# A change to a kernel

A Trainium2 kernel in Tile for eight cores. Each change is traced through the code before it is run; then its result is given, and at the end why.

## The inputs

From the reference program:

~~~python
kernel_name = 'mk_seq_preln_d2_jaxref_r8_026ea9'
~~~

The reference program's inputs, by name, type and shape, before any split over the cores:

~~~text
L0_attn_x: bfloat16 [2, 1024, 128]
L0_attn_W_Q: bfloat16 [16, 64, 128]
L0_attn_b_Q: bfloat16 [16, 64]
L0_attn_W_K: bfloat16 [16, 64, 128]
L0_attn_b_K: bfloat16 [16, 64]
L0_attn_W_V: bfloat16 [16, 64, 128]
L0_attn_b_V: bfloat16 [16, 64]
L0_attn_W_O: bfloat16 [16, 128, 64]
L0_attn_b_O: bfloat16 [128]
L0_ffn_wg_red: bfloat16 [16, 128]
L0_ffn_wg: bfloat16 [8, 16]
L0_ffn_w1: bfloat16 [8, 128, 512]
L0_ffn_b1: bfloat16 [8, 512]
L0_ffn_w2: bfloat16 [8, 512, 128]
L0_ffn_b2: bfloat16 [8, 128]
L1_attn_fc1_w: bfloat16 [128, 128]
L1_attn_fc1_b: bfloat16 [128]
L1_attn_in_proj_w: bfloat16 [512, 128]
L1_attn_conv_w: bfloat16 [256, 4]
L1_attn_conv_b: bfloat16 [256]
L1_attn_x_proj_w: bfloat16 [40, 256]
L1_attn_dt_proj_w: bfloat16 [256, 8]
L1_attn_dt_proj_b: bfloat16 [256]
L1_attn_A_log: bfloat16 [256, 16]
L1_attn_D: bfloat16 [256]
L1_attn_out_proj_w: bfloat16 [128, 256]
L1_attn_fc2_w: bfloat16 [128, 128]
L1_attn_fc2_b: bfloat16 [128]
L1_ffn_gate_w: bfloat16 [8, 128]
L1_ffn_gate_b: bfloat16 [8]
L1_ffn_rms_w: bfloat16 [8]
L1_ffn_w1: bfloat16 [8, 128, 256]
L1_ffn_b1: bfloat16 [8, 256]
L1_ffn_w2: bfloat16 [8, 256, 128]
L1_ffn_b2: bfloat16 [8, 128]
~~~

## The kernel

This version passes the check below. Parts that the changes do not touch are left out, as marked.

~~~python
import ml_dtypes
import numpy as np
import concourse.bass as bass
from concourse import mybir
BF = mybir.dt.bfloat16
F32 = mybir.dt.float32
I32 = mybir.dt.int32
AF = mybir.ActivationFunctionType
ALU = mybir.AluOpType
AX = mybir.AxisListType
ET = mybir.EngineType
G8 = [list(range(8))]
M_LIM = 6.25
C_LIM = 200.0
def input_shard_spec():
    q4 = ("core_b", "hbm")
    return {
        "L0_attn_x": ("core_a", None, None),
        "L1_attn_dt_proj_w": (q4, None),
        "L1_attn_dt_proj_b": (q4,),
        "L1_attn_A_log": (q4, None),
        "L1_attn_D": (q4,),
    }
def _consts():
    bf = ml_dtypes.bfloat16
    ident = np.eye(128, dtype=np.float32)
    sel = np.zeros((64, 8, 8, 16), np.float32)
    for cc in range(64):
        sel[cc, cc // 8, cc % 8, :] = 1.0
    red = np.ascontiguousarray(sel.transpose(2, 3, 1, 0)).reshape(128, 8 * 64)
# ... lines 31 to 38 left out
    return dict(
        ident=ident.astype(bf), identf=ident, sel=sel2.astype(bf), red=red.astype(bf),
        hmask=np.repeat(np.eye(4, dtype=np.float32), 32, 0).astype(bf),
        ineg=ineg.astype(bf), blk=blk.astype(bf),
    )
def kernel(tc, ins, outs):
    nc = tc.nc
    V, S, P, T, SP = nc.vector, nc.scalar, nc.gpsimd, nc.tensor, nc.sync
    I = {k.replace("L0_", "a_").replace("L1_", "b_"): v[(slice(None),) * len(v.shape)] for k, v in ins.items()}
    cst = {k: nc.inline_tensor(v, name="k_" + k) for k, v in _consts().items()}
    with (
        tc.sbuf_pool(name="w", bufs=1) as W,
        tc.sbuf_pool(name="wk", bufs=2) as K,
        tc.psum_pool(name="ps", bufs=2) as PS,
        nc.allow_non_contiguous_dma(reason="small weight layouts"),
        nc.allow_low_precision(reason="bf16 matmul operands"),
        tc.manual_schedule(engines={ET.PE, ET.DVE, ET.Activation, ET.Pool}),
    ):
        def big(name="big", dt=F32):
            return PS.tile([128, 1024], dt, tag="big", bufs=2, name=name)
        def acc(name="acc"):
            return PS.tile([128, 512], F32, tag="acc", bufs=1, name=name)
        def sm(name="sm", dt=F32):
            return PS.tile([128, 512 if dt == F32 else 1024], dt, tag="sm", bufs=3, name=name)
        def wt(shape, dt, name):
            return W.tile(shape, dt, name=name)
        ones = wt([128, 128], BF, "ones")
        V.memset(ones[:], 1.0)
        def warm(n):
            wp = sm("warm")
            for _ in range(n):
                T.matmul(wp[:].rearrange("p (a b) -> p a b", a=4), lhsT=ones[:], rhs=ones[:].unsqueeze(1).to_broadcast([128, 4, 128]), start=True, stop=True)
        apid = S.partition_id()
        xb = wt([128, 2, 128], BF, "xb")
        for i in range(2):
            own = S.snap((apid % 4) * 256 + i * 128)
            S.dma_start(out=xb[:, i, :], in_=I["a_attn_x"][0, bass.ds(own, 128), :])
        xs_ = [wt([128, 2, 128], BF, f"xs{j}") for j in range(4)]
        def load_x(j):
            SP.dma_start(out=xs_[j][:], in_=I["a_attn_x"][0, j * 256 : j * 256 + 256, :].rearrange("(p i) d -> p i d", p=128))
        load_x(0)
# ... lines 80 to 88 left out
        P.dma_start(out=bq[:], in_=I["a_attn_b_Q"].rearrange("(a h) (k two) -> a (h k) two", a=4, two=2))
# ... lines 90 to 95 left out
        P.dma_start(out=hmask[:], in_=cst["hmask"][:, :])
# ... lines 97 to 156 left out
        sel = wt([128, 8, 128], BF, "sel")
# ... lines 158 to 160 left out
        red = wt([128, 8, 64], BF, "red")
# ... lines 162 to 182 left out
        eps = wt([128, 1], F32, "eps")
# ... lines 184 to 195 left out
        yz = wt([64, 2, 1024], BF, "yz")
# ... lines 197 to 200 left out
        vb = V.snap(vpid // 4)
# ... lines 202 to 206 left out
        def stats(src, n, name):
            st = K.tile([128, n, 6], F32, name=name + "st", tag=f"lnst{n}")
            mv = K.tile([128, n, 2], F32, name=name + "mv", tag=f"lnmv{n}", bufs=4)
            for i in range(n):
                V.bn_stats(out=st[:, i, :], in_=src[i])
            for i in range(n):
                V.bn_aggr(out=mv[:, i, :], in_=st[:, i, :])
            return mv
        def rstd_act(mv, n, name):
            rs = K.tile([128, n], F32, name=name + "rs", tag=f"lnrs{n}", bufs=4)
            S.activation(out=rs[:], in_=mv[:, :, 1], func=AF.Ln, bias=eps[:])
            S.activation(out=rs[:], in_=rs[:], func=AF.Exp, scale=-0.5)
            return rs
        def rstd(v, n, name, e=1e-5):
            rs = K.tile([128, n], F32, name=name + "rp", tag=f"lnrp{n}", bufs=4)
            P.tensor_scalar(out=rs[:], in0=v, scalar1=e, scalar2=None, op0=ALU.add)
            P.tensor_tensor(out=rs[:], in0=rs[:], in1=mhalf[:, 0:n], op=ALU.pow)
            return rs
        def run(*lists):
            lists = [list(x) for x in lists]
            while any(lists):
                for x in lists:
                    if x:
                        x.pop(0)()
        def apply(dst, src, mv, rs, i):
            V.tensor_scalar(out=dst, in0=src, scalar1=mv[:, i, 0:1], scalar2=rs[:, i : i + 1], op0=ALU.subtract, op1=ALU.mult)
        xnT = [wt([128, 256], BF, f"xnT{j}") for j in range(4)]
        xnTo = wt([128, 256], BF, "xnTo")
        M = wt([128, 16, 128], BF, "M")
        cb = wt([128, 16], F32, "cb")
        def make_m():
            mps = [big("mp"), big("mp")]
            for a in range(4):
                for two in range(2):
                    for h in range(4):
                        r = slice(32 * h, 32 * h + 32)
                        c = slice(two * 128, two * 128 + 128)
                        o = (h % 2) * 512 + a * 128
                        T.matmul(mps[h // 2][:, o : o + 128], lhsT=wq[r, a, c], rhs=wk[r, a, c], start=(two == 0), stop=(two == 1),
                                 tile_position=(32 * h, 0), skip_group_check=True)
            return mps
        def evac_m(mps, a0, a1):
            for g in range(2):
                S.copy(M[:].rearrange("p (a h) d -> p h a d", h=4)[:, 2 * g : 2 * g + 2, a0:a1],
                       mps[g][:].rearrange("p (h a d) -> p h a d", h=2, a=4)[:, :, a0:a1])
        def ln1_apply(xn, src, mv, rs, i):
            V.tensor_scalar(out=xn[:, i, :], in0=src[:, i, :], scalar1=mv[0], scalar2=mv[1], op0=ALU.subtract, op1=ALU.mult)
        class Ln1:
            def __init__(self, src, dst, name):
                self.src, self.dst, self.name = src, dst, name
                self.xn = wt([128, 2, 128], BF, name + "xn")
            def stats(self, i=None):
                r = range(2) if i is None else (i,)
                mv = stats([self.src[:, k, :] for k in r], len(r), self.name)
                if i != 1:
                    self.rs = [None, None]
                    self.mv = [None, None]
                for n, k in enumerate(r):
                    self.mv[k] = mv[:, n, 0:1]
                return mv
            def rstd(self, mv, fast=True, i=None):
                n = 2 if i is None else 1
                rs = rstd_act(mv, n, self.name) if fast else rstd(mv[:, :, 1], n, self.name)
                for m, k in enumerate(range(2) if i is None else (i,)):
                    self.rs[k] = rs[:, m : m + 1]
            def apply(self, i=None):
                for k in range(2) if i is None else (i,):
                    V.tensor_scalar(out=self.xn[:, k, :], in0=self.src[:, k, :], scalar1=self.mv[k], scalar2=self.rs[k],
                                    op0=ALU.subtract, op1=ALU.mult)
            def tr(self, i=None):
                self.tp = sm("tp", BF)
                for k in range(2) if i is None else (i,):
                    T.transpose(self.tp[:, k * 128 : k * 128 + 128], self.xn[:, k, :], ident[:])
            def copy(self, eng, i=None):
                c = slice(0, 256) if i is None else slice(i * 128, i * 128 + 128)
                (S.copy if eng is S else V.tensor_copy)(self.dst[:, c], self.tp[:, c])
        Yall = wt([128, 32, 128], BF, "Yall")
        def make_y(i):
            qh, hq = i // 4, i % 4
            yp = sm("yp")
            for h in range(4):
                T.matmul(yp[:, h * 128 : h * 128 + 128], lhsT=M[:, 4 * hq + h, :], rhs=xnTo[:, qh * 128 : qh * 128 + 128], start=True, stop=True)
            V.tensor_add(Yall[:, 4 * i : 4 * i + 4, :], yp[:].rearrange("p (h q) -> p h q", h=4), cb[:, 4 * hq : 4 * hq + 4].unsqueeze(2).to_broadcast([128, 4, 128]))
        wvT = wt([128, 1024], BF, "wvT")
        def make_v(it):
            hq, sp = it // 4, it % 4
            vp = sm("vp")
            for i in range(2):
                T.matmul(vp[:, i * 256 : i * 256 + 256], lhsT=xnT[sp][:, i * 128 : i * 128 + 128],
                         rhs=wvT[:, hq * 256 : hq * 256 + 256], start=True, stop=True)
            V.tensor_copy(vaug[:, 2 * sp : 2 * sp + 2, 4 * hq : 4 * hq + 4, 0:64], vp[:].rearrange("p (i h k) -> p i h k", i=2, h=4))
# ... lines 298 to 304 left out
        xno.rstd(mo, i=0)
# ... lines 306 to 316 left out
        V.tensor_tensor(out=bqb[:], in0=bqT[:].unsqueeze(3).to_broadcast([128, 2, 4, 4]), in1=hmask[:].unsqueeze(1).unsqueeze(1).to_broadcast([128, 2, 4, 4]), op=ALU.mult)
        xn1[0].copy(V)
        wp = acc("wvp")
        wp = wp[:].bitcast(BF)
# ... lines 321 to 344 left out
        def flag_a():
            for a in range(2):
                m = K.tile([128, 8, 128], F32, name="msq", tag="dA", bufs=4)
                P.tensor_mul(m[:], M[:, 8 * a : 8 * a + 8, :], M[:, 8 * a : 8 * a + 8, :])
                msq.append(m)
        def flag_b(a):
            V.reduce_sum(fs[:, 4 * a : 4 * a + 4], msq[a // 2][:, 4 * (a % 2) : 4 * (a % 2) + 4, :], axis=AX.X)
        def flag_c():
            V.tensor_scalar_mul(fs[:, 0:16], fs[:, 0:16], 1.0 / M_LIM)
            V.scalar_tensor_tensor(out=fs[:, 16:32], in0=cb[:], scalar=1.0 / C_LIM, in1=cb[:], op0=ALU.mult, op1=ALU.mult)
        def flag_d():
            fp = sm("fp")
            T.matmul(fp[0:1, 0:32], lhsT=onesf[:], rhs=fs[:], start=True, stop=True)
            fm = wt([1, 1], F32, "fm")
            V.reduce_max(fm[:], fp[0:1, 0:32], axis=AX.X)
            V.tensor_scalar(out=flg[:], in0=fm[:], scalar1=1.0, scalar2=None, op0=ALU.is_gt)
# ... lines 361 to 363 left out
        def prep_wo(i):
            wp = sm("wop", BF)
            for a in range(4):
                T.transpose(wp[:, a * 128 : a * 128 + 128], wo[:, 8 * i + 2 * a : 8 * i + 2 * a + 2, :].rearrange("p h k -> p (h k)"), ident[:])
            if i == 0:
                T.transpose(wp[:, 512:520], bv[:], ident[0:8, 0:8])
            V.tensor_copy(woT[:, 4 * i : 4 * i + 4].rearrange("p a d -> p (a d)"), wp[:, 0:512])
            if i == 0:
                V.tensor_copy(bvT[:], wp[:, 512:520])
        ccol = wt([128, 1], BF, "ccol")
        def prep_crow_a():
            cp = sm("cp")
            for a in range(8):
                T.matmul(cp[:, 0:1], lhsT=woT[:, a, :], rhs=bvT[:, a : a + 1], start=(a == 0), stop=(a == 7))
            V.tensor_copy(ccol[:], cp[:, 0:1])
        def prep_crow_b():
            cp = sm("cpr")
            T.matmul(cp[0:1, 0:128], lhsT=ccol[:], rhs=ident[:], start=True, stop=False)
            T.matmul(cp[0:1, 0:128], lhsT=ones[0:1, 0:1], rhs=bo[:], start=False, stop=True)
            V.tensor_copy(crow[:], cp[0:1, 0:128])
# ... lines 384 to 386 left out
        def prep_gate_a():
            V.tensor_copy(wgf[:], wg[:])
            wgsq = wt([8, 16], F32, "wgsq")
            V.tensor_mul(wgsq[:], wgf[:], wgf[:])
            V.reduce_sum(wgn[:], wgsq[:], axis=AX.X)
        def prep_gate_s():
            P.tensor_scalar(out=wgn[:], in0=wgn[:], scalar1=1e-8, scalar2=None, op0=ALU.max)
            P.tensor_tensor(out=wgn[:], in0=wgn[:], in1=mhalf[0:8, 0:1], op=ALU.pow)
        wgrf = wt([16, 128], F32, "wgrf")
        wguT = wt([16, 8], F32, "wguT")
        def prep_gate_b():
            V.tensor_scalar_mul(wgf[:], wgf[:], wgn[:])
            V.tensor_copy(wgrf[:], wgr[:])
        def prep_gate_c():
            gp = sm("gp")
            T.transpose(gp[0:16, 0:8], wgf[:], identf[0:8, 0:8])
            V.tensor_copy(wguT[:], gp[0:16, 0:8])
        def prep_gate_d():
            gp = sm("gp2")
            T.matmul(gp[:, 0:8], lhsT=wgrf[:], rhs=wguT[:], start=True, stop=True)
            V.tensor_copy(WgT[:], gp[:, 0:8])
# ... lines 408 to 415 left out
        def prep_conv_a():
            V.tensor_copy(f1b5[:, 0:4], fc1b[:].to_broadcast([128, 4]))
            mp = sm("inpT", BF)
            for ct in range(2):
                T.transpose(mp[:, ct * 128 : ct * 128 + 128], inpx[:, ct, :], ident[:])
            T.transpose(mp[:, 256:320], inpz[:], ident[0:64, 0:64])
            V.tensor_copy(inpT[:], mp[:, 0:256])
            V.tensor_copy(zT[:], mp[:, 256:320])
        def prep_conv_b():
            mp = sm("WxTp")
            T.matmul(mp[:, 0:256], lhsT=fc1[:], rhs=inpT[:], start=True, stop=True)
            T.matmul(mp[:, 256:320], lhsT=fc1[:], rhs=zT[:], start=True, stop=True)
            for n in range(2):
                T.matmul(mp[64 * n : 64 * n + 64, 320:321], lhsT=zT[:], rhs=fc1b[:], start=True, stop=True)
            V.tensor_copy(Wx0[:], mp[:, 0:256])
            V.tensor_copy(WzT[:], mp[:, 256:320])
            V.tensor_copy(bz[:], mp[:, 320:321])
        def prep_conv_c():
            cv = cwb[:].rearrange("p c w -> p w c")
            V.tensor_mul(WxT[:, :, 64:320], Wx0[:].unsqueeze(1).to_broadcast([128, 4, 256]), cv)
            V.tensor_copy(WxT[:, :, 0:64], WxT[:, :, 256:320])
        def prep_conv_d0():
            mp = sm("bLp")
            T.matmul(mp[0:5, 0:256], lhsT=f1b5[:], rhs=inpT[:], start=True, stop=False)
            T.matmul(mp[0:5, 0:256], lhsT=e4[:], rhs=convb[:], start=False, stop=True)
            return mp
        def prep_conv_d(mp):
            V.tensor_mul(biasL[:, 64:320], mp[0:5, 0:256], cw5[:])
            V.tensor_mul(biasL[:, 0:64], mp[0:5, 192:256], cw5[:, 192:256])
        def prep_conv_e():
            mp = sm("bTp")
            for n in range(2):
                for ct in range(2):
                    c0 = (64 if n == 0 else 0) + ct * 128
                    T.matmul(mp[:, 2 * n + ct : 2 * n + ct + 1], lhsT=biasL[0:5, c0 : c0 + 128], rhs=ineg[:, 3:4], start=True, stop=True)
            V.tensor_copy(biasT[:], mp[:, 0:4])
# ... lines 452 to 455 left out
        def vcol(v):
            return (64 if v < 2 else 0) + (v % 2) * 128
        dtwT = wt([8, 64], BF, "dtwT")
        def prep_xp():
            mp = sm("xpT", BF)
            for v in range(4):
                T.transpose(mp[:, v * 40 : v * 40 + 40], xpw[:, vcol(v) : vcol(v) + 128], ident[0:40, 0:40])
            V.tensor_copy(xpTs[:].rearrange("p a b -> p (a b)"), mp[:, 0:160])
            mp = sm("dtwTp", BF)
            T.transpose(mp[0:8, 0:64], dtw[:], ident[0:64, 0:64])
            V.tensor_copy(dtwT[:], mp[0:8, 0:64])
        def prep_bc():
            for v in range(4):
                P.tensor_copy(Bl[:, v], xpTs[:, v, 8:24].unsqueeze(1).to_broadcast([128, 8, 16]))
                P.tensor_copy(Cl[:, v], xpTs[:, v, 24:40].unsqueeze(1).to_broadcast([128, 8, 16]))
        def prep_dt():
            mp = sm("dtp")
            for v in range(4):
                T.matmul(mp[:, v * 64 : v * 64 + 64], lhsT=xpw[0:8, vcol(v) : vcol(v) + 128], rhs=dtwT[:], start=True, stop=True)
            V.tensor_copy(WdT[:].rearrange("p a b -> p (a b)"), mp[:, 0:256])
        Asel = wt([128, 8, 128], BF, "Asel")
        Aex = wt([128, 16], F32, "Aex")
        diagD = wt([128, 64], BF, "diagD")
        def prep_A():
            S.activation(out=Aex[:], in_=alog[:], func=AF.Exp)
            dD = wt([128, 1], F32, "dD")
            P.tensor_copy(dD[:], dD16[:])
            for n in range(2):
                r = slice(64 * n, 64 * n + 64)
                P.tensor_scalar_mul(diagD[r, :], ident[r, 64 * n : 64 * n + 64], dD[r, :])
            P.tensor_scalar_mul(Aex[:], Aex[:], -1.0)
            P.tensor_mul(Asel[:].rearrange("p k (c n) -> p (k c) n", n=16), sel[:].rearrange("p k (c n) -> p (k c) n", n=16),
                         Aex[:].unsqueeze(1).to_broadcast([128, 64, 16]))
# ... lines 489 to 491 left out
        rwb = wt([128, 1, 8], F32, "rwb")
        c2s = wt([1, 128], BF, "c2s")
        def prep_out_a():
            mp = sm("fc2T", BF)
            T.transpose(mp[:, 0:128], fc2[:], ident[:])
            T.transpose(mp[:, 128:136], gw[:], ident[0:8, 0:8])
            V.tensor_copy(fc2T[:], mp[:, 0:128])
            V.tensor_copy(gwT[:], mp[:, 128:136])
            mp = sm("rwb")
            T.matmul(mp[:, 0:8], lhsT=ones[0:1, :], rhs=rw16[:], start=True, stop=True)
            T.matmul(mp[0:1, 128:256], lhsT=ones[0:8, 0:1], rhs=c2[:], start=True, stop=True)
            V.tensor_copy(rwb[:, 0, :], mp[:, 0:8])
            V.tensor_copy(c2s[:], mp[0:1, 128:256])
        def prep_out_b():
            mp = sm("wofp")
            for j in range(4):
                T.matmul(mp[0:64, j * 128 : j * 128 + 128], lhsT=outp[:, j * 64 : j * 64 + 64], rhs=fc2T[:], start=True, stop=True)
            V.tensor_copy(Wof[:].rearrange("p a d -> p (a d)"), mp[0:64, :])
        Ob = [wt([128, 4, 64], BF, f"Ob{i}") for i in range(8)]
        OT = wt([128, 8, 256], BF, "OT")
# ... lines 512 to 519 left out
        def norm_quad(i, op, width=4):
            rc = K.tile([128, 4, 1], F32, name="rc", tag="rc")
            ov = op[:, 0:260].rearrange("p (h k) -> p h k", h=4)
            V.reciprocal(rc[:], ov[:, :, 64:65])
            V.tensor_mul(Ob[i][:], ov[:, :, 0:64], rc[:].to_broadcast([128, 4, 64]))
        def ot_quad(i):
            qh, hq = i // 4, i % 4
            tp = sm("otp", BF)
            for a in range(2):
                T.transpose(tp[:, a * 128 : a * 128 + 128], Ob[i][:, 2 * a : 2 * a + 2, :].rearrange("p h k -> p (h k)"), ident[:])
            V.tensor_copy(OT[:, 2 * hq : 2 * hq + 2, qh * 128 : qh * 128 + 128], tp[:, 0:256].rearrange("p (a q) -> p a q", a=2))
        def chain_a0(qh, ap_=None):
            ap_ = ap_ or sm("ap_")
            for hp in range(6):
                T.matmul(ap_[:, 0:128], lhsT=OT[:, hp, qh * 128 : qh * 128 + 128], rhs=woT[:, hp, :], start=(hp == 0), stop=False)
            return ap_
        def chain_a(qh, ap_=None):
            ap_ = ap_ or chain_a0(qh)
            T.matmul(ap_[:, 0:128], lhsT=ones[0:1, :], rhs=crow[:], start=False, stop=False)
            for hp in range(6, 8):
                T.matmul(ap_[:, 0:128], lhsT=OT[:, hp, qh * 128 : qh * 128 + 128], rhs=woT[:, hp, :], start=False, stop=(hp == 7))
            V.tensor_add(x1[:, qh, :], ap_[:, 0:128], xb[:, qh, :])
            return stats([x1[:, qh, :]], 1, f"l2{qh}")
        def chain_b(qh, mv, rs=None):
            rs = rs if rs is not None else rstd(mv[:, :, 1], 1, f"l2{qh}")
            xn2 = K.tile([128, 128], F32, name="xn2", tag="xn2")
            apply(xn2[:], x1[:, qh, :], mv, rs, 0)
            return xn2
        def chain_c(qh, xn2):
            tp = sm("x2T")
            T.transpose(tp[:, 0:128], xn2[:], identf[:])
            V.tensor_copy(x2Tb[qh][:], tp[:, 0:128])
            V.tensor_copy(x2Tf[qh][:], tp[:, 0:128])
        def chain_d(qh):
            gp = sm("glog")
            T.matmul(gp[:, 0:8], lhsT=x2Tf[qh][:], rhs=WgT[:], start=True, stop=True)
            lm = K.tile([128, 1], F32, name="lm", tag="lm")
            V.reduce_max(lm[:], gp[:, 0:8], axis=AX.X)
            V.tensor_scalar(out=gsub[qh][:], in0=gp[:, 0:8], scalar1=lm[:], scalar2=None, op0=ALU.subtract)
            eq = K.tile([128, 8], F32, name="eq", tag="eq")
            V.scalar_tensor_tensor(out=eq[:], in0=gp[:, 0:8], scalar=lm[:], in1=eidx[:], op0=ALU.is_equal, op1=ALU.mult)
            first = K.tile([128, 1], F32, name="first", tag="first")
            V.reduce_max(first[:], eq[:], axis=AX.X)
            V.tensor_scalar(out=gm[qh][:], in0=eq[:], scalar1=first[:], scalar2=None, op0=ALU.is_equal)
        def gate_exp(qh, fast):
            S.activation(out=gsub[qh][:], in_=gsub[qh][:], func=AF.Exp if fast else AF.Tanh, scale=1.0 if fast else 0.5)
        def chain_e(qh, fast):
            if fast:
                V.reduce_sum(score[qh][:], gsub[qh][:], axis=AX.X)
            else:
                V.tensor_scalar(out=gsub[qh][:], in0=gsub[qh][:], scalar1=-1.0, scalar2=1.0, op0=ALU.mult, op1=ALU.add)
                V.reciprocal(gsub[qh][:], gsub[qh][:])
                V.reduce_sum(score[qh][:], gsub[qh][:], axis=AX.X)
                V.tensor_scalar(out=score[qh][:], in0=score[qh][:], scalar1=2.0, scalar2=-8.0, op0=ALU.mult, op1=ALU.add)
            V.reciprocal(score[qh][:], score[qh][:])
            V.tensor_scalar_mul(gm[qh][:], gm[qh][:], score[qh][:])
        def chain_f(qh):
            gp = sm("gmT")
            T.transpose(gp[0:8, 0:128], gm[qh][:], identf[:])
            V.tensor_copy(gmT[qh][:], gp[0:8, 0:128])
        ops = {}
        def qk(it):
            sc = big("sc")
            for i in range(2):
                T.matmul(sc[:, i * 512 : i * 512 + 512], lhsT=xnT[it % 4][:, i * 128 : i * 128 + 128],
                         rhs=Yall[:, it // 4 * 4 : it // 4 * 4 + 4, :].rearrange("p h q -> p (h q)"), start=True, stop=True)
            return sc
        def av(it):
            qd, sp = it // 4, it % 4
            if sp == 0:
                ops[qd] = acc("op")
            op = ops[qd]
            for i in range(2):
                for h in range(4):
                    T.matmul(op[:, h * 65 : h * 65 + 65], lhsT=Es[it][:, i, h * 128 : h * 128 + 128],
                             rhs=vaug[:, 2 * sp + i, 4 * (qd % 4) + h, :],
                             start=(sp == 0 and i == 0 and h == 0), stop=(sp == 3 and i == 1), skip_group_check=True)
            if sp == 3:
                norm_quad(qd, op)
        st_ = {}
        misc = {
# ... lines 601 to 617 left out
            21: [prep_crow_a],
            22: [lambda: st_.update(ap=chain_a0(0, None)), lambda: flag_b(2)],
            23: [lambda: ot_quad(4), lambda: flag_b(3), prep_crow_b],
            24: [lambda: make_y(7), flag_c],
            25: [lambda: st_.update(mv=chain_a(0, st_["ap"])), lambda: st_.update(rs=rstd(st_["mv"][:, :, 1], 1, "l20"))],
            27: [lambda: ot_quad(5), lambda: st_.update(xn2=chain_b(0, st_["mv"], st_["rs"]))],
            28: [flag_d, lambda: chain_c(0, st_["xn2"])],
# ... lines 625 to 630 left out
        for it in range(32):
            E = K.tile([128, 2, 512], BF, name="E", tag="row", bufs=13)
# ... lines 633 to 638 left out
            if 0 < it < 16:
                make_v(it)
            for f in misc.get(it, []):
                f()
        av(30)
        rv = nc.values_load(flg[0:1, 0:1], min_val=0, max_val=1,
                            skip_runtime_bounds_check_because="the flag is the result of a comparison, 0 or 1")
        warm(2)
        av(31)
        warm(2)
        def slow_attention():
            with tc.For_i(0, 16) as i:
                op = acc("sop")
                for h in range(2):
                    ss = big("ss")
                    for j in range(4):
                        T.matmul(ss[:, j * 256 : j * 256 + 256], lhsT=Yall[:, bass.ds(2 * i + h, 1), :].rearrange("p o q -> p (o q)"), rhs=xnT[j][:],
                                 start=True, stop=True)
                    nm = K.tile([128, 1], F32, name="nm", tag="nm")
                    V.reduce_max(nm[:], ss[:], axis=AX.X)
                    V.tensor_scalar_mul(nm[:], nm[:], -0.125)
                    Eq = K.tile([128, 1024], BF, name="Eq", tag="row", bufs=13)
                    S.activation(out=Eq[:], in_=ss[:], func=AF.Exp, scale=0.125, bias=nm[:])
                    tp = sm("etp", BF)
                    for st in range(8):
                        T.transpose(tp[:, st * 128 : st * 128 + 128], Eq[:, st * 128 : st * 128 + 128], ident[:])
                    Et = K.tile([128, 8, 128], BF, name="Et", tag="row", bufs=13)
                    V.tensor_copy(Et[:].rearrange("p a b -> p (a b)"), tp[:])
                    for st in range(8):
                        T.matmul(op[:, h * 65 : h * 65 + 65], lhsT=Et[:, st, :], rhs=vaug[:, st, bass.ds((i % 8) * 2 + h, 1), :].rearrange("p o k -> p (o k)"),
                                 start=(h == 0 and st == 0), stop=(st == 7), skip_group_check=True)
                rc = K.tile([128, 2, 1], F32, name="src", tag="src")
                ov = op[:, 0:130].rearrange("p (h k) -> p h k", h=2)
                V.reciprocal(rc[:], ov[:, :, 64:65])
                so = K.tile([128, 2, 64], BF, name="so", tag="so")
                V.tensor_mul(so[:], ov[:, :, 0:64], rc[:].to_broadcast([128, 2, 64]))
                tp = sm("sotp", BF)
                T.transpose(tp[:, 0:128], so[:].rearrange("p h k -> p (h k)"), ident[:])
                V.tensor_copy(OT[:].rearrange("p a q -> p (a q)")[:, bass.ds((i % 8) * 256 + (i // 8) * 128, 128)], tp[:, 0:128])
            tp = sm("obp", BF)
            for a in range(2):
                T.transpose(tp[:, a * 128 : a * 128 + 128], OT[:, 6 + a, 128:256], ident[:])
            V.tensor_copy(Ob[7][:].rearrange("p h k -> p (h k)"), tp[:, 0:256])
            mv = chain_a(0)
            chain_c(0, chain_b(0, mv))
            chain_d(0)
            gate_exp(0, True)
            chain_e(0, True)
        with tc.If(rv > 0, preferred_fallthrough_block=False):
            slow_attention()
        S.preload_act_table_set("gelu_and_others")
        hTs = {}
        accs = [[wt([128, 128], F32, f"moe{i}{o}") for o in range(2)] for i in range(2)]
        def moe_bias(s):
            ep = s % 4
            hps = big("hps")
            for o in range(2):
                T.matmul(hps[:, o * 512 : o * 512 + 512], lhsT=b1r[64 * o : 64 * o + 4, ep, :], rhs=blk[64 * o : 64 * o + 4, :], start=True, stop=True,
                         tile_position=(64 * o, 0))
            return hps
        def moe_mm1(s, hps=None):
            qh, ep = s // 4, s % 4
            hps = hps or moe_bias(s)
            for o in range(2):
                for t in range(4):
                    c = o * 512 + t * 128
                    T.matmul(hps[:, c : c + 128], lhsT=w1[ep][:, o, t * 128 : t * 128 + 128], rhs=x2Tb[qh][:], start=False, stop=True,
                             skip_group_check=True)
            hT = K.tile([128, 1024], BF, name="hT", tag="row", bufs=13)
            S.activation(out=hT[:], in_=hps[:], func=AF.Gelu)
            hTs[s] = hT
        def moe_mm2(s):
# ... lines 711 to 716 left out
            if ep == 2:
                T.matmul(yp[:, 256:384], lhsT=gmT[qh][:], rhs=b2[:], start=True, stop=True)
            def stt(o, first=None):
                V.scalar_tensor_tensor(out=accs[qh][o][:], in0=yp[:, o * 128 : o * 128 + 128], scalar=gm[qh][:, 2 * ep + o : 2 * ep + o + 1],
                                       in1=first if first is not None else accs[qh][o][:], op0=ALU.mult, op1=ALU.add)
            a0, a1 = accs[qh]
            if ep == 0:
                return [lambda: stt(0, x1[:, qh, :]), lambda: V.tensor_scalar_mul(a1[:], yp[:, 128:256], gm[qh][:, 1:2])]
            if ep == 3:
                return [lambda: stt(0),
                        lambda: V.scalar_tensor_tensor(out=x2[:, qh, :], in0=yp[:, 128:256], scalar=gm[qh][:, 7:8], in1=a0[:], op0=ALU.mult, op1=ALU.add)]
            if ep == 2:
                return [lambda: stt(0), lambda: stt(1), lambda: V.tensor_add(a1[:], a1[:], yp[:, 256:384]), lambda: V.tensor_add(a0[:], a0[:], a1[:])]
# ... lines 730 to 732 left out
        def ln3(qh, beside=()):
            mv = stats([x2[:, qh, :]], 1, f"l3{qh}")
            rs = rstd(mv[:, :, 1], 1, f"l3{qh}")
            for f in beside:
                f()
            xn3 = K.tile([128, 128], BF, name="xn3", tag="xn3")
            apply(xn3[:], x2[:, qh, :], mv, rs, 0)
            return xn3
        def ln3_t(qh, xn3):
            tp = sm("x3T", BF)
            T.transpose(tp[:, 0:128], xn3[:], ident[:])
            V.tensor_copy(x3T[qh][:], tp[:, 0:128])
        hp = moe_bias(0)
        ot_quad(7)
        ap_ = chain_a0(1)
        mv = chain_a(1, ap_)
        moe_mm1(0, hp)
        moe_mm1(1)
        xn2 = chain_b(1, mv)
        run(moe_mm2(0))
        moe_mm1(2)
        chain_f(0)
        chain_c(1, xn2)
        run(moe_mm2(1))
        chain_d(1)
        gate_exp(1, False)
        moe_mm1(3)
        chain_e(1, False)
        run(moe_mm2(2))
        moe_mm1(4)
# ... lines 763 to 769 left out
        ln3_t(0, xn3)
        moe_mm1(7)
        S.preload_act_table_set("silu_and_others")
        run(moe_mm2(6))
        prep_conv_a()
        run(moe_mm2(7))
        xn3 = ln3(1, [prep_conv_b])
        bL = prep_conv_d0()
        prep_xp()
        warm(3)
        with tc.collective(replica_groups=G8, shared_outs=[ev[:]], sems=2) as cc:
            for qh in range(2):
                if qh == 1:
                    ln3_t(1, xn3)
                inc = cc.remote_dma_broadcast_einops(ev[:, :, qh * 128 : qh * 128 + 128], x3T[qh][:], remote_sem=cc.sems[qh], repeat="R p f -> S p R f")
            for qh in range(2):
                cc.wait_inc(cc.sems[qh], inc, acquire=[ev[:]])
        prep_conv_d(bL)
        prep_conv_c()
        prep_dt()
        prep_conv_e()
        prep_bc()
        warm(5)
        xs = ev[:].rearrange("p r f -> p (r f)")
        u = wt([128, 2, 2, 512], BF, "u")
        zs = wt([128, 512], BF, "zs")
        dp = acc("dp")
        for n in range(2):
            T.matmul(dp[64 * n : 64 * n + 64, :], lhsT=dtbr[:], rhs=ones5[:], start=True, stop=False, skip_group_check=True)
        def seq(t0, cnt):
            return xs[:, bass.ds(tb * 1024 + t0, cnt)]
        def conv(n, ct, o):
            c0 = vcol(2 * n + ct)
            for w in (3, 2, 1, 0):
                d = 3 - w if n == 0 else 0
                T.matmul(o[:, d:512], lhsT=WxT[:, w, c0 : c0 + 128], rhs=seq(n * 512 + w - 3 + d, 512 - d), start=(w == 3), stop=False, skip_group_check=True)
                if w == 3 and n == 0:
                    T.matmul(o[:, 0:3], lhsT=biasL[:, c0 : c0 + 128], rhs=ineg[:, 0:3], start=False, stop=False, skip_group_check=True)
            S.activation(out=u[:, n, ct, :], in_=o[:, 0:512], func=AF.Silu, bias=biasT[:, 2 * n + ct : 2 * n + ct + 1])
        conv(0, 0, sm("up00"))
        conv(0, 1, sm("up01"))
        zp = big("zp")
        for m in range(2):
            T.matmul(zp[0:64, m * 512 : m * 512 + 512], lhsT=WzT[:], rhs=seq(m * 512, 512), start=True, stop=True)
        for m in range(2):
            S.activation(out=zs[64 * m : 64 * m + 64, :], in_=zp[0:64, m * 512 : m * 512 + 512], func=AF.Silu, bias=bz[0:64, :])
        prep_out_a()
        prep_out_b()
        conv(1, 0, sm("up10"))
        conv(1, 1, big("up11"))
        S.preload_act_table_set("natural_log_exp_and_others")
        for ct in range(2):
            for n in range(2):
                T.matmul(dp[64 * n : 64 * n + 64, :], lhsT=WdT[:, 2 * n + ct, :], rhs=u[:, n, ct, :], start=False, stop=(ct == 1), skip_group_check=True)
        sp1 = wt([128, 512], F32, "sp1")
        S.activation(out=sp1[:], in_=dp[:], func=AF.Exp)
        S.activation(out=sp1[:], in_=sp1[:], func=AF.Ln, bias=1.0)
        Bb = wt([128, 1024], BF, "Bb")
        Cb = wt([128, 1024], BF, "Cb")
        def bc(dst, lw):
            bp = big("bp")
            for n in range(2):
                for ct in range(2):
                    T.matmul(bp[:, n * 512 : n * 512 + 512], lhsT=lw[:, 2 * n + ct].rearrange("p a b -> p (a b)"), rhs=u[:, n, ct, :],
                             start=(ct == 0), stop=(ct == 1))
            S.copy(dst[:], bp[:])
        bc(Bb, Bl)
        dt = wt([128, 512], BF, "dt")
        V.scalar_tensor_tensor(out=dt[:], in0=dp[:], scalar=88.0, in1=sp1[:], op0=ALU.max, op1=ALU.min)
        du = wt([128, 512], BF, "du")
        for n in range(2):
            r = slice(64 * n, 64 * n + 64)
            V.tensor_mul(du[r, :], dt[r, :], u[r, n, 0, :])
        def dta(k):
            ap2 = big("dA")
            for n in range(2):
                r = slice(64 * n, 64 * n + 64)
                T.matmul(ap2[:, n * 512 : n * 512 + 512], lhsT=Asel[r, k, :], rhs=dt[r, :], start=True, stop=True)
            dA = K.tile([128, 1024], F32, name="dA", tag="dA", bufs=4)
            S.activation(out=dA[:], in_=ap2[:], func=AF.Exp)
            return dA
        def dbu(k):
            dup = big("dup")
            for n in range(2):
                r = slice(64 * n, 64 * n + 64)
                T.matmul(dup[:, n * 512 : n * 512 + 512], lhsT=sel[r, k, :], rhs=du[r, :], start=True, stop=True)
            dBu = K.tile([128, 1024], BF, name="dBu", tag="row", bufs=13)
            if k == 0:
                V.tensor_mul(dBu[:], dup[:], Bb[:])
            else:
                dus = K.tile([128, 1024], BF, name="dus", tag="row", bufs=13)
                S.copy(dus[:], dup[:])
                P.tensor_mul(dBu[:], dus[:], Bb[:])
            return dBu
        ya = acc("ya")
        dA, dB = {}, {}
        def prepare(k):
            dA[k] = dta(k)
            dB[k] = dbu(k)
        dB[0] = dbu(0)
        dA[0] = dta(0)
        dB[1] = dbu(1)
        dA[1] = dta(1)
        bc(Cb, Cl)
        for n in range(2):
            r = slice(64 * n, 64 * n + 64)
            T.matmul(ya[r, :], lhsT=diagD[r, :], rhs=u[r, n, 0, :], start=True, stop=False, skip_group_check=True)
        prepare(2)
        def reduce_k(k, hc):
            for n in range(2):
                T.matmul(ya[64 * n : 64 * n + 64, :], lhsT=red[:, k, :], rhs=hc[:, n * 512 : n * 512 + 512], start=False, stop=(k == 7),
                         skip_group_check=True)
        pend = []
        for k in range(8):
            hs = K.tile([128, 1024], BF, name="hs", tag="row", bufs=13)
            hc = K.tile([128, 1024], BF, name="hc", tag="row", bufs=13)
            if k < 7:
                V.tensor_tensor_scan(out=hs[:], data0=dA[k][:], data1=dB[k][:], initial=0.0, op0=ALU.mult, op1=ALU.add)
                if k + 3 < 8:
                    prepare(k + 3)
                (P if k in (2, 4, 6) else V).tensor_mul(hc[:], hs[:], Cb[:])
            else:
                for n in range(2):
                    c = slice(n * 512, n * 512 + 512)
                    V.tensor_tensor_scan(out=hs[:, c], data0=dA[k][:, c], data1=dB[k][:, c], initial=0.0 if n == 0 else hs[:, 511:512], op0=ALU.mult, op1=ALU.add)
                    V.tensor_mul(hc[:, c], hs[:, c], Cb[:, c])
            pend.append((k, hc))
            while len(pend) > 2:
                reduce_k(*pend.pop(0))
        for a in pend:
            reduce_k(*a)
        for n in range(2):
            r = slice(64 * n, 64 * n + 64)
            V.tensor_mul(yz[:, bass.ds(vb, 1), n * 512 : n * 512 + 512].rearrange("p o f -> p (o f)"), ya[r, :], zs[r, :])
        ey = wt([64, 8, 256], BF, "ey")
        with tc.collective(replica_groups=G8, shared_outs=[ey[:]], sems=1) as cc:
            (recv,) = cc.sems
            inc = cc.remote_dma_broadcast_einops(ey[:], yz[:].rearrange("p b (s f) -> p (b s) f", s=4), remote_sem=recv, rearrange="R p S f -> S p R f")
            cc.wait_inc(recv, inc, acquire=[ey[:]])
        S.preload_act_table_set("gelu_and_others")
        warm(7)
        x3 = wt([128, 2, 128], F32, "x3")
        x4T = [wt([128, 128], BF, f"x4T{i}") for i in range(2)]
        mvs, rss = [], []
        eyv = ey[:].rearrange("p o (i f) -> p o f i", i=2)
        for i in range(2):
            mp = sm("mo")
            T.matmul(mp[:, 0:128], lhsT=ones[0:1, :], rhs=fc2b[:], start=True, stop=False)
            for r in range(4):
                T.matmul(mp[:, 0:128], lhsT=eyv[:, bass.ds(tb * 4 + r, 1), :, i].rearrange("p o f -> p (o f)"), rhs=Wof[:, r, :],
                         start=False, stop=(r == 3))
            V.tensor_add(x3[:, i, :], mp[:, 0:128], x2[:, i, :])
            mvs.append(stats([x3[:, i, :]], 1, f"l4{i}"))
            rss.append(rstd(mvs[i][:, :, 1], 1, f"l4{i}"))
        def ffn_bias(a, hps):
            for o in range(2):
                T.matmul(hps[o], lhsT=c1r[64 * o : 64 * o + 4, a, :], rhs=blk[64 * o : 64 * o + 4, :], start=True, stop=True, tile_position=(64 * o, 0))
            return hps
        def ffn_mm1(i, a, hps):
            for o in range(2):
                for j in range(4):
                    k = a * 8 + o * 4 + j
                    T.matmul(hps[o][:, j * 128 : j * 128 + 128], lhsT=v1w[:, k // 2, (k % 2) * 128 : (k % 2) * 128 + 128], rhs=x4T[i][:], start=False, stop=True,
                             skip_group_check=True)
        def ffn_gelu(hp):
            hT = K.tile([128, 1024], BF, name="hT1", tag="row", bufs=13)
            if isinstance(hp, list):
                for o in range(2):
                    S.activation(out=hT[:, o * 512 : o * 512 + 512], in_=hp[o][:], func=AF.Gelu)
            else:
                S.activation(out=hT[:], in_=hp[:], func=AF.Gelu)
            return hT
        def banks(hp):
            return [hp[o][:] for o in range(2)] if isinstance(hp, list) else [hp[:, o * 512 : o * 512 + 512] for o in range(2)]
        hp00, hp01 = big("hp00"), big("hp01")
        for a, hp in ((0, hp00), (1, hp01)):
            ffn_bias(a, banks(hp))
        warm(5)
        xn4 = wt([128, 2, 128], BF, "xn4")
        def ln4(i):
            apply(xn4[:, i, :], x3[:, i, :], mvs[i], rss[i], 0)
            tp = sm("x4T", BF)
            T.transpose(tp[:, 0:128], xn4[:, i, :], ident[:])
            V.tensor_copy(x4T[i][:], tp[:, 0:128])
        def gate(i):
            o = gp[:, i * 8 : i * 8 + 8]
            T.matmul(o, lhsT=x4T[i][:], rhs=gwT[:], start=True, stop=False)
            T.matmul(o, lhsT=ones[0:1, :], rhs=gb[:], start=False, stop=True)
        ln4(0)
        warm(1)
        ffn_mm1(0, 0, banks(hp00))
        h0 = [ffn_gelu(hp00)]
        ln4(1)
        ffn_mm1(0, 1, banks(hp01))
        h0.append(ffn_gelu(hp01))
        hp10 = [acc("hp10"), sm("hp10")]
        ffn_bias(0, banks(hp10))
        gp = sm("g1")
        gate(0)
        gate(1)
        ffn_mm1(1, 0, banks(hp10))
        l1 = wt([128, 2, 8], F32, "l1")
        V.tensor_copy(l1[:].rearrange("p a e -> p (a e)"), gp[:, 0:16])
        sq = wt([128, 2, 8], F32, "sq")
        V.tensor_mul(sq[:], l1[:], l1[:])
        V.tensor_mul(l1[:], l1[:], rwb[:].to_broadcast([128, 2, 8]))
        ms = wt([128, 2], F32, "ms")
        V.reduce_sum(ms[:], sq[:], axis=AX.X)
        lm1 = wt([128, 2], F32, "lm1")
        V.reduce_max(lm1[:], l1[:], axis=AX.X)
        rm = rstd(ms[:], 2, "rms", e=8.0 * float(np.finfo(np.float32).eps))
        for i in range(2):
            V.tensor_scalar(out=l1[:, i, :], in0=l1[:, i, :], scalar1=lm1[:, i : i + 1], scalar2=rm[:, i : i + 1], op0=ALU.subtract, op1=ALU.mult)
        th1 = wt([128, 2, 8], F32, "th1")
        ng = wt([128, 2], F32, "ng")
        def gate1():
            S.activation(out=th1[:], in_=l1[:], func=AF.Tanh, scale=float(np.sqrt(8.0)))
            V.tensor_scalar(out=th1[:], in0=th1[:], scalar1=-1.0, scalar2=1.0, op0=ALU.mult, op1=ALU.add)
            V.reciprocal(th1[:], th1[:])
            V.reduce_sum(ng[:], th1[:], axis=AX.X)
            V.tensor_scalar(out=ng[:], in0=ng[:], scalar1=2e-6, scalar2=1.0 - 8e-6, op0=ALU.mult, op1=ALU.add)
            V.reciprocal(ng[:], ng[:])
        eo = [wt([128, 8, 128], BF, f"eo{i}") for i in range(2)]
        xo = [wt([128, 128], BF, f"xo{i}") for i in range(2)]
        def ffn_out(yp, hT, a):
            if a == 0:
                T.matmul(yp[:, 0:128], lhsT=ones[0:1, :], rhs=c2s[:], start=True, stop=False)
            for k in range(8 * a, 8 * a + 8):
                T.matmul(yp[:, 0:128], lhsT=hT[:, (k % 8) * 128 : (k % 8) * 128 + 128], rhs=v2w[:, k, :], start=False, stop=(k == 15))
        def fin(i, yp):
            V.scalar_tensor_tensor(out=xo[i][:], in0=yp[:, 0:128], scalar=ng[:, i : i + 1], in1=x3[:, i, :], op0=ALU.mult, op1=ALU.add)
        h1 = [ffn_gelu(hp10)]
        gate1()
        hp11 = big("hp11")
        ffn_bias(1, banks(hp11))
        ffn_mm1(1, 1, banks(hp11))
        h1.append(ffn_gelu(hp11))
        y0 = sm("yp1")
        ffn_out(y0, h0[0], 0)
# ... lines 1009 to 1019 left out
        for i, eng in enumerate((SP, S)):
            eng.dma_start(out=outs[0][:, :, :].flatten().rearrange("(r j p d) -> j p r d", r=8, j=2, p=128)[i], in_=eo[i][:])
~~~

## The check

Each version is built for the chip and then run in the instruction-level simulator with its race detector on. The run must end, and the outputs must be finite and agree with the reference within bounds. A version can fail by a data race, a semaphore race, a deadlock, NaN or inf, wrong values, a read of memory that it has not written, or a refusal by the build. The simulator fills memory that was never written with NaN and refuses most reads of bytes that still belong to an earlier tile. Tile gives a tile its slot at its first write; tiles of one tag take their slots in the order in which the code first writes them, while other ready work may be reordered; a deadlock over slots is found when the kernel is built. The race detector takes semaphore waits and drains, with what follows from them, as order. Queue order serves between TensorE's matmuls and transposes, except in the row-tile case below; on another engine it does not order a compute instruction's write after an earlier compute instruction's read, whatever the distance. It also counts as data races, when nothing orders them, two engines on one PSUM bank and 32-partition quadrant, reads included; two matmuls from different row tiles of one tiling mode into one bank and quadrant; and two Pool instructions in which different Q7 cores both read or both write the same 16 partitions, the cores being counted from each operand's start partition. A wait on an engine's compute instruction covers its earlier compute instructions. Most reads of SBUF or PSUM bytes last written under another tensor's name are refused, padding included.

## Change 1, to the kernel above

~~~diff
--- before.py
+++ after.py
@@ -64,10 +64,10 @@
             return W.tile(shape, dt, name=name)
         ones = wt([128, 128], BF, "ones")
         V.memset(ones[:], 1.0)
-        def warm(n):
-            wp = sm("warm")
+        def warm(n, kind=None):
+            wp = (kind or sm)("warm")
             for _ in range(n):
-                T.matmul(wp[:].rearrange("p (a b) -> p a b", a=4), lhsT=ones[:], rhs=ones[:].unsqueeze(1).to_broadcast([128, 4, 128]), start=True, stop=True)
+                T.matmul(wp[:, 0:512].rearrange("p (a b) -> p a b", a=4), lhsT=ones[:], rhs=ones[:].unsqueeze(1).to_broadcast([128, 4, 128]), start=True, stop=True)
         apid = S.partition_id()
         xb = wt([128, 2, 128], BF, "xb")
         for i in range(2):
@@ -645,7 +645,7 @@
                             skip_runtime_bounds_check_because="the flag is the result of a comparison, 0 or 1")
         warm(2)
         av(31)
-        warm(2)
+        ap_ = chain_a0(1)
         def slow_attention():
             with tc.For_i(0, 16) as i:
                 op = acc("sop")
@@ -659,7 +659,7 @@
                     V.tensor_scalar_mul(nm[:], nm[:], -0.125)
                     Eq = K.tile([128, 1024], BF, name="Eq", tag="row", bufs=13)
                     S.activation(out=Eq[:], in_=ss[:], func=AF.Exp, scale=0.125, bias=nm[:])
-                    tp = sm("etp", BF)
+                    tp = big("etp", BF)
                     for st in range(8):
                         T.transpose(tp[:, st * 128 : st * 128 + 128], Eq[:, st * 128 : st * 128 + 128], ident[:])
                     Et = K.tile([128, 8, 128], BF, name="Et", tag="row", bufs=13)
@@ -684,6 +684,7 @@
             chain_d(0)
             gate_exp(0, True)
             chain_e(0, True)
+            chain_a0(1, ap_)
         with tc.If(rv > 0, preferred_fallthrough_block=False):
             slow_attention()
         S.preload_act_table_set("gelu_and_others")
@@ -744,7 +745,6 @@
             V.tensor_copy(x3T[qh][:], tp[:, 0:128])
         hp = moe_bias(0)
         ot_quad(7)
-        ap_ = chain_a0(1)
         mv = chain_a(1, ap_)
         moe_mm1(0, hp)
         moe_mm1(1)
@@ -776,7 +776,7 @@
         xn3 = ln3(1, [prep_conv_b])
         bL = prep_conv_d0()
         prep_xp()
-        warm(3)
+        warm(3, big)
         with tc.collective(replica_groups=G8, shared_outs=[ev[:]], sems=2) as cc:
             for qh in range(2):
                 if qh == 1:
@@ -789,7 +789,7 @@
         prep_dt()
         prep_conv_e()
         prep_bc()
-        warm(5)
+        warm(5, big)
         xs = ev[:].rearrange("p r f -> p (r f)")
         u = wt([128, 2, 2, 512], BF, "u")
         zs = wt([128, 512], BF, "zs")
@@ -849,65 +849,92 @@
             S.activation(out=dA[:], in_=ap2[:], func=AF.Exp)
             return dA
         def dbu(k):
-            dup = big("dup")
+            dBu = K.tile([128, 1024], BF, name="dBu", tag="row", bufs=13)
+            dup = [sm("dup0"), sm("dup0")] if k == 0 else big("dup")
             for n in range(2):
                 r = slice(64 * n, 64 * n + 64)
-                T.matmul(dup[:, n * 512 : n * 512 + 512], lhsT=sel[r, k, :], rhs=du[r, :], start=True, stop=True)
-            dBu = K.tile([128, 1024], BF, name="dBu", tag="row", bufs=13)
-            if k == 0:
-                V.tensor_mul(dBu[:], dup[:], Bb[:])
-            else:
+                c = slice(n * 512, n * 512 + 512)
+                T.matmul(dup[n][:] if k == 0 else dup[:, c], lhsT=sel[r, k, :], rhs=du[r, :], start=True, stop=True)
+                if k == 0:
+                    V.tensor_mul(dBu[:, c], dup[n][:], Bb[:, c])
+            if k > 0:
                 dus = K.tile([128, 1024], BF, name="dus", tag="row", bufs=13)
                 S.copy(dus[:], dup[:])
                 P.tensor_mul(dBu[:], dus[:], Bb[:])
             return dBu
-        ya = acc("ya")
-        dA, dB = {}, {}
-        def prepare(k):
-            dA[k] = dta(k)
-            dB[k] = dbu(k)
+        dA, dB, hS, hC = {}, {}, {}, {}
+        def scan(k, halves=1):
+            hS[k] = K.tile([128, 1024], BF, name="hs", tag="row", bufs=13)
+            for n in range(halves):
+                c = slice(n * 1024 // halves, (n + 1) * 1024 // halves)
+                V.tensor_tensor_scan(out=hS[k][:, c], data0=dA[k][:, c], data1=dB[k][:, c], initial=0.0 if n == 0 else hS[k][:, 511:512],
+                                     op0=ALU.mult, op1=ALU.add)
+        def times_c(k, engs):
+            hC[k] = K.tile([128, 1024], BF, name="hc", tag="row", bufs=13)
+            for n, eng in enumerate(engs):
+                c = slice(n * 1024 // len(engs), (n + 1) * 1024 // len(engs))
+                eng.tensor_mul(hC[k][:, c], hS[k][:, c], Cb[:, c])
+        def reduce_k(k, last=False):
+            for n in range(2):
+                T.matmul(ya[n][64 * n : 64 * n + 64, :], lhsT=red[:, k, :], rhs=hC[k][:, n * 512 : n * 512 + 512], start=False, stop=last,
+                         skip_group_check=True)
+        dA[0] = dta(0)
         dB[0] = dbu(0)
-        dA[0] = dta(0)
         dB[1] = dbu(1)
         dA[1] = dta(1)
+        dB[2] = dbu(2)
         bc(Cb, Cl)
+        ya = [acc("ya0"), sm("ya1")]
         for n in range(2):
             r = slice(64 * n, 64 * n + 64)
-            T.matmul(ya[r, :], lhsT=diagD[r, :], rhs=u[r, n, 0, :], start=True, stop=False, skip_group_check=True)
-        prepare(2)
-        def reduce_k(k, hc):
-            for n in range(2):
-                T.matmul(ya[64 * n : 64 * n + 64, :], lhsT=red[:, k, :], rhs=hc[:, n * 512 : n * 512 + 512], start=False, stop=(k == 7),
-                         skip_group_check=True)
-        pend = []
-        for k in range(8):
-            hs = K.tile([128, 1024], BF, name="hs", tag="row", bufs=13)
-            hc = K.tile([128, 1024], BF, name="hc", tag="row", bufs=13)
-            if k < 7:
-                V.tensor_tensor_scan(out=hs[:], data0=dA[k][:], data1=dB[k][:], initial=0.0, op0=ALU.mult, op1=ALU.add)
-                if k + 3 < 8:
-                    prepare(k + 3)
-                (P if k in (2, 4, 6) else V).tensor_mul(hc[:], hs[:], Cb[:])
-            else:
-                for n in range(2):
-                    c = slice(n * 512, n * 512 + 512)
-                    V.tensor_tensor_scan(out=hs[:, c], data0=dA[k][:, c], data1=dB[k][:, c], initial=0.0 if n == 0 else hs[:, 511:512], op0=ALU.mult, op1=ALU.add)
-                    V.tensor_mul(hc[:, c], hs[:, c], Cb[:, c])
-            pend.append((k, hc))
-            while len(pend) > 2:
-                reduce_k(*pend.pop(0))
-        for a in pend:
-            reduce_k(*a)
+            T.matmul(ya[n][r, :], lhsT=diagD[r, :], rhs=u[r, n, 0, :], start=True, stop=False, skip_group_check=True)
+        dA[2] = dta(2)
+        dB[3] = dbu(3)
+        dA[3] = dta(3)
+        scan(0)
+        scan(1)
+        times_c(0, [V])
+        reduce_k(0)
+        dB[4] = dbu(4)
+        dA[4] = dta(4)
+        scan(2)
+        dB[5] = dbu(5)
+        dA[5] = dta(5)
+        times_c(1, [P])
+        scan(3)
+        times_c(2, [V])
+        reduce_k(2)
+        dB[6] = dbu(6)
+        dA[6] = dta(6)
+        reduce_k(1)
+        scan(4)
+        dB[7] = dbu(7)
+        dA[7] = dta(7)
+        times_c(3, [P])
+        scan(5)
+        times_c(4, [V])
+        times_c(5, [V, P])
+        reduce_k(4)
+        warm(4, big)
+        scan(6)
+        reduce_k(3)
+        reduce_k(5)
+        warm(4, big)
+        scan(7)
+        times_c(6, [V])
+        reduce_k(6)
+        times_c(7, [V, V])
+        reduce_k(7, last=True)
         for n in range(2):
             r = slice(64 * n, 64 * n + 64)
-            V.tensor_mul(yz[:, bass.ds(vb, 1), n * 512 : n * 512 + 512].rearrange("p o f -> p (o f)"), ya[r, :], zs[r, :])
+            V.tensor_mul(yz[:, bass.ds(vb, 1), n * 512 : n * 512 + 512].rearrange("p o f -> p (o f)"), ya[n][r, :], zs[r, :])
         ey = wt([64, 8, 256], BF, "ey")
         with tc.collective(replica_groups=G8, shared_outs=[ey[:]], sems=1) as cc:
             (recv,) = cc.sems
             inc = cc.remote_dma_broadcast_einops(ey[:], yz[:].rearrange("p b (s f) -> p (b s) f", s=4), remote_sem=recv, rearrange="R p S f -> S p R f")
             cc.wait_inc(recv, inc, acquire=[ey[:]])
         S.preload_act_table_set("gelu_and_others")
-        warm(7)
+        warm(8, big)
         x3 = wt([128, 2, 128], F32, "x3")
         x4T = [wt([128, 128], BF, f"x4T{i}") for i in range(2)]
         mvs, rss = [], []
@@ -944,7 +971,7 @@
         hp00, hp01 = big("hp00"), big("hp01")
         for a, hp in ((0, hp00), (1, hp01)):
             ffn_bias(a, banks(hp))
-        warm(5)
+        warm(2)
         xn4 = wt([128, 2, 128], BF, "xn4")
         def ln4(i):
             apply(xn4[:, i, :], x3[:, i, :], mvs[i], rss[i], 0)
@@ -956,7 +983,6 @@
             T.matmul(o, lhsT=x4T[i][:], rhs=gwT[:], start=True, stop=False)
             T.matmul(o, lhsT=ones[0:1, :], rhs=gb[:], start=False, stop=True)
         ln4(0)
-        warm(1)
         ffn_mm1(0, 0, banks(hp00))
         h0 = [ffn_gelu(hp00)]
         ln4(1)
@@ -972,14 +998,14 @@
         V.tensor_copy(l1[:].rearrange("p a e -> p (a e)"), gp[:, 0:16])
         sq = wt([128, 2, 8], F32, "sq")
         V.tensor_mul(sq[:], l1[:], l1[:])
-        V.tensor_mul(l1[:], l1[:], rwb[:].to_broadcast([128, 2, 8]))
         ms = wt([128, 2], F32, "ms")
         V.reduce_sum(ms[:], sq[:], axis=AX.X)
+        rm = rstd(ms[:], 2, "rms", e=8.0 * float(np.finfo(np.float32).eps))
+        V.tensor_mul(l1[:], l1[:], rwb[:].to_broadcast([128, 2, 8]))
         lm1 = wt([128, 2], F32, "lm1")
         V.reduce_max(lm1[:], l1[:], axis=AX.X)
-        rm = rstd(ms[:], 2, "rms", e=8.0 * float(np.finfo(np.float32).eps))
-        for i in range(2):
-            V.tensor_scalar(out=l1[:, i, :], in0=l1[:, i, :], scalar1=lm1[:, i : i + 1], scalar2=rm[:, i : i + 1], op0=ALU.subtract, op1=ALU.mult)
+        V.tensor_sub(l1[:], l1[:], lm1[:].unsqueeze(2).to_broadcast([128, 2, 8]))
+        V.tensor_mul(l1[:], l1[:], rm[:].unsqueeze(2).to_broadcast([128, 2, 8]))
         th1 = wt([128, 2, 8], F32, "th1")
         ng = wt([128, 2], F32, "ng")
         def gate1():
~~~

### Trace

Step 1. Hunks in order.
- `warm` gains `kind` and writes `wp[:, 0:512]`.
- `warm(2)` after `av(31)` becomes `ap_ = chain_a0(1)`, so one `sm` bank is held across the `If`. The later call goes.
- In `slow_attention`, `etp` moves from tag `sm` to `big`, and `chain_a0(1, ap_)` is appended.
- `warm(3)`, `warm(5)` and `warm(7)` become `big` warms, the last with 8.
- `dbu(0)` writes two `sm` banks. `ya` becomes `[acc, sm]`. The scan loop is unrolled and reordered over tags `row` (13), `dA` (4) and `big` (2).
- `warm(5)` becomes `warm(2)`, and `warm(1)` goes.
- The gate's rms is reordered, and two `tensor_scalar` become `tensor_sub` and `tensor_mul` with broadcasts.

Step 2. `warm`. An `sm` F32 tile has 512 columns and a `big` one 1024, so `wp[:, 0:512]` is one bank either way, and 4×128 fits it. PSUM holds `big` 2×2, `acc` 1 and `sm` 3, which is 8 banks, and no tag grows.

Step 3. Does the early `chain_a0(1)` read OT before it is written? It reads `OT[:, hp, 128:256]` for hp 0..5. `ot_quad(i)` writes rows `2*hq, 2*hq+1`, so these come from quads 4, 5 and 6. Quads 4 and 5 stand at `misc` 23 and 27. Quad 6 stands in left-out lines of `misc`. No printed line between the loop and the old `chain_a0(1)` calls it, and the old call needed it, so it is placed earlier. Quad 7 gives rows 6 and 7, which only `chain_a(1, ap_)` reads, after `ot_quad(7)`. This closes for the printed lines.

Step 4. The slow branch. `ap_` holds one of three `sm` slots until `chain_a` adds it into x1. Inside the loop `sm` serves only `sotp`, read by the V copy. After it come `obp`, `ap_` of `chain_a0(0)`, `x2T` and `glog`, each read before the next is needed, and two slots serve them. `big` serves `ss`, `etp`, `ss`, `etp`. Each `ss` ends at the Exp that makes Eq, and each `etp` at the copy to Et. Eight transposes fill all 1024 bf16 columns of `etp` before that copy, so nothing unwritten is read.

Is the restored sum right? The branch rewrites OT for every `(i % 8, i // 8)`, then `chain_a0(1, ap_)` starts with `start=(hp == 0)`. The Trainium skill's PSUM page says that such a first matmul clears the bits of the bank in its quadrants and overwrites, so the stale sum goes even if it held inf. Rows 6 and 7 come again from `Ob[7]` through `ot_quad(7)`. With the flag at 0 the first sum stays. The second start falls on a group that never had a stop, without `skip_group_check`. Whether the builder minds is not printed. On the chip the overwrite is defined.

The name `ap_` is a kernel local bound before the branch is traced, and `chain_a(0)` has its own parameter. No other matmul enters that bank while it is held.

Step 5. `dbu(0)`. `dup[n]` are two separate `sm` banks. Row tile 0 writes the first and row tile 64 the second, so no bank takes both. `V.tensor_mul(dBu[:, c], dup[n][:], Bb[:, c])` has one PSUM input, which is legal, and Bb was written by `bc(Bb, Bl)`. Both halves of dBu are written before `scan(0)`.

Step 6. `ya`. `ya0` takes the only `acc` slot after `dp`. The last reader of `dp` is the `dt` instruction, which stands earlier. `ya1` takes an `sm` slot. The two `dup0` end in V multiplies that precede it, so three slots suffice, and no other `sm` tile is written until `mo`, after the yz multiplies. The diagD matmul starts `ya[n][r, :]`. The reduce matmuls then add into the same 64 partitions and 512 columns, and the final multiply reads exactly those. Each n has a bank of its own, so V reading `ya[0]` does not meet PE writing `ya[1]`.

Step 7. The order of k. Scans run 0,1,2,3,4,5,6,7. `times_c` runs 0,1,2,3,4,5,6,7. `reduce_k` runs 0,2,1,4,3,5,6,7, so each is added once and 7 has the stop. Every `dA[k]` and `dB[k]` is set before `scan(k)`: 0 to 3 before `scan(0)`, 4 before `scan(2)`, 5 before `scan(3)`, 6 before `scan(4)`, 7 before `scan(5)`. Cb is written before `times_c(0)`. `scan` always takes one half, so `initial=0.0` over 1024 columns, as it was for k < 7. For k = 7 the old chained halves carried column 511 across, which is the same recurrence.

Step 8. Can slots lock?
- Tag `dA`: dA0..dA3 fill four. dA4 comes after `scan(0)` and `scan(1)`, leaving dA2, dA3, dA4. dA5 comes after `scan(2)`, dA6 after `scan(3)`, dA7 after `scan(4)`, three live each time.
- Tag `row`: before `scan(0)` dB0..dB3 live, four. After `scan(1)`: dB2, dB3, hs0, hs1. After `times_c(1)`: dB3, dB4, dB5, hc1, hs2. After `dbu(7)`, hs3, dB5, dB6, dB7, hs4 live with a dus at most. The two late pending products hc3 and hc5 keep it well under 13.
- In `dbu(k>0)` the dus is first written before dBu, and both wait only on earlier text.
- Tag `big`: each dup, dA and bp ends in an ACT instruction placed right after it.

In text order no first write waits on something later, so no cycle forms.

Step 9. The split product `times_c(5, [V, P])`. V writes columns 0:512 and Pool 512:1024 of `hC[5]`. The ranges are disjoint and all operands are in SBUF. Pool operands all start at partition 0, so each core stays on its own 16 partitions. `reduce_k(5)` depends on both writers, and Tile makes those semaphores.

Step 10. `big` warms without readers. After `warm(8, big)`, hp00 or hp01 may take the slot, whose `ffn_bias` matmuls are row tiles of K=4. Is that an unordered write pair? Warm uses all 128 rows and fills only bank 0 of the slot. Bank 0 then gets row tile 0, a different tiling mode, so it is not two row tiles of one mode. The skill's TensorE page states that matmuls start and end in program order. The row-64 matmul goes to bank 1, which warm leaves alone and whose earlier dta or dup writes were read by ACT. The warm before `zp` is followed by K=128 matmuls. No conflict remains here.

Step 11. The gate. `sq` reads l1 before the rwb multiply in both versions, and `rstd` reads only ms. lm1 is the maximum of the scaled l1 in both. `(l1 - lm1) * rm` with `[128, 2, 8]` broadcasts equals the old per-column form. All operands are F32 in SBUF at partition 0, so the quadrant rule for two SBUF inputs holds. The V write of l1 after the V read for sq is a dependence that Tile tracks.

Step 12. Weighing. No printed line yields a race, a slot cycle or a changed sum. The riskiest new access is the `ap_` bank held across the `If` and restarted inside it. On the chip the restart is closed by `start=(hp == 0)`, and the held bank by three `sm` slots against at most two others needed. The remaining doubt is a check on the unfinished group, and the left-out place of `ot_quad(6)`. The forecast is a pass.

Verdict before the run: it passes the check (chance of passing: 80 in 100).

### Result

The version passed the check.

## Why change 1 passed

A near version deadlocked:

~~~text
concourse.bass_interp.DeadlockException: Deadlock detected!
Tile etp_1232 (needed by I-1209, BassTileLoopBlock from kernel.py::650) is waiting for a slot of tag 'sm' of pool 'ps' (bufs=3); only 1 of that tag's slots is held (by ap__1201), but this control-flow block can't start until as many are free as its body uses.
If the tiles on a line above must be live at the same time, raise bufs= for their tag or give some of them another tag.
Core 0 deadlocked waiting for tile slot etp_1232 (space=PSUM, bytes=262144, tag=Some("sm_ps_101")) in instruction I-1209
[cut]
~~~

From that version to this one:

~~~diff
--- before.py
+++ after.py
@@ -660,5 +660,5 @@
                     Eq = K.tile([128, 1024], BF, name="Eq", tag="row", bufs=13)
                     S.activation(out=Eq[:], in_=ss[:], func=AF.Exp, scale=0.125, bias=nm[:])
-                    tp = sm("etp", BF)
+                    tp = big("etp", BF)
                     for st in range(8):
                         T.transpose(tp[:, st * 128 : st * 128 + 128], Eq[:, st * 128 : st * 128 + 128], ident[:])
~~~

The easiest place to break is the `sm` bank that `ap_ = chain_a0(1)` now holds across `slow_attention`. Tag `sm` has three slots, and `chain_a(1, ap_)` frees this one only after the `If`. The deciding rule comes from the message, for the loop that it names: this control-flow block cannot start until as many slots of the tag are free as its body uses.

In the near version the loop body first writes three `sm` tiles: `etp` for each of the two values of `h`, and `sotp`. With `ap_` holding one slot only two remain, so the loop never starts. That fits the message, which names `etp` as waiting and `ap_` as the sole holder; the count of three is read from the code, as the message does not print it.

`tp = big("etp", BF)` leaves only `sotp` on `sm` in the loop body, and two free slots are enough. After the loop the branch writes `obp`, `ap_`, `x2T` and `glog` on `sm`, four more tiles, and the version still passed with `ap_` held; so a plain count of tiles is borne out here for the loop only, not for the `If`. On `big` the body writes `ss`, `etp`, `ss`, `etp`, four tiles over two slots, so the need cannot exceed the tag's `bufs`; there the printed code shows no tile held across the branch, since `hp = moe_bias(0)` follows it. In the kernel before the change, `chain_a0(1)` also stood after the branch, so no `sm` slot was held and the same `etp` line was safe.

On the chip the values hold too: if the branch runs, `chain_a0(1, ap_)` restarts the bank with `start=(hp == 0)`.

On a chip. No chip run of this version is shown, and a pass in the simulator leaves that open.

The trace in hindsight. Steps 4 and 12 decided it: they found the bank held across the `If` and its restart. Their slot argument follows tiles in turn and does not reach the rule that the message gives, that the block waits at entry for as many slots as its body uses; so the danger of `etp` on `sm` was never stated. The pass settles the place of `ot_quad(6)`, which step 3 left on unseen lines, as far as this check goes; of the unfinished group, restarted only in the slow branch, it shows no more than that the build accepts it. Whether the flag took the slow branch in that run is not shown.

To carry over. When a tile is moved to live across a loop that does not use it, count the tiles of its tag that the loop's body first writes, up to the tag's `bufs`: plan for as many slots to be free when the loop starts, even if the body could reuse them in turn.
